# A change to a kernel

A Trainium2 kernel in raw Bass. Each change is traced through the code before it is run; then its result is given, and at the end why.

## The inputs

From the reference program:

~~~python
kernel_name = 'mk_gnn_resnorm_d4_gnn_r32_a80f78'
~~~

The reference program's inputs, by name, type and shape:

~~~text
x: float32 [3125, 128]
src: int32 [100000]
dst: int32 [100000]
edge_attr_64: float32 [100000, 64]
edge_weight: float32 [100000]
node_type_100: int32 [3125]
L0_gnn_Ws: float32 [5, 128, 128]
L0_gnn_bs: float32 [5, 128]
L1_gnn_W1: float32 [128, 128]
L1_gnn_as1: float32 [4, 32]
L1_gnn_ad1: float32 [4, 32]
L1_gnn_b1: float32 [128]
L1_gnn_W2: float32 [128, 128]
L1_gnn_as2: float32 [4, 32]
L1_gnn_ad2: float32 [4, 32]
L1_gnn_b2: float32 [128]
L1_gnn_W3: float32 [128, 128]
L1_gnn_as3: float32 [1, 128]
L1_gnn_ad3: float32 [1, 128]
L1_gnn_b3: float32 [128]
L2_gnn_emb: float32 [100, 128]
L2_gnn_Wd: float32 [64, 128]
L2_gnn_bd: float32 [128]
L2_gnn_Wc: float32 [256, 128]
L2_gnn_bc: float32 [128]
L3_gnn_W1: float32 [128, 128]
L3_gnn_b1: float32 [128]
L3_gnn_W2: float32 [128, 128]
L3_gnn_b2: float32 [128]
~~~

## The kernel

This version passes the check below. Parts that the changes do not touch are left out, as marked.

~~~python
from contextlib import ExitStack
import numpy as np
import concourse.bass as bass
from concourse import mybir
P = 128
N, E, D = 3125, 100000, 128
NB = -(-N // P)
NP_ = NB * P
T = 784
EP = P * T
SLOTS = 4
CT = 14
CT0 = 7
# ... lines 14 to 16 left out
GB = 3
NG = -(-NB // GB)
NL0 = 5
# ... lines 20 to 25 left out
CSCALE = 2.0 ** 40
GSZ, SSZ = 1904, 1904
PASSES = [dict(kind="first", H=0, RW=2 * D, W=D, CT=CT0)]
PASSES += [dict(kind="max", H=0, RW=D, W=D, CT=CT) for _ in range(NL0 - 1)]
PASSES += [dict(kind="gat", H=h, RW=D + 2 * h, W=D + 2 * h, CT=CT) for h in (4, 4)]
NPASS = len(PASSES)
for k, ps in enumerate(PASSES):
# ... lines 33 to 35 left out
    ps["chunk_base"] = SLOTS * ps["slot_base"]
CF = 8
# ... lines 38 to 43 stand in the diff
    ALU, ACT, AX = mybir.AluOpType, mybir.ActivationFunctionType, mybir.AxisListType
    ctx = ExitStack()
    with ctx:
        def sb(name, shape, dt=fp32):
            return ctx.enter_context(nc.sbuf_tensor(name, shape, dt))
        def sem(name):
            return ctx.enter_context(nc.semaphore(name))
        def dram(name, shape):
            return nc.dram_tensor(name, shape, fp32, kind="Internal").ap()
        table = {w: dram(f"table{w}", (NP_, w)) for w in (2 * D, D, D + 8)}
        runs = {w: dram(f"runs{w}", (EP, w)) for w in (D, D + 8)}
        adj = dram("adj", (NP_, NP_))
        runs_cf = dram("runs_cf", (EP, D))
        starts_ad = {h: dram(f"starts_ad{h}", (EP, h)) for h in (4,)}
        src_i = sb("src_i", [P, T + SLOTS * CT], i32)
# ... lines 59 to 62 left out
        idx = [sb(f"idx{b}", [P, CT], i32) for b in range(SLOTS)]
# ... lines 64 to 67 left out
        X = sb("X", [P, NB, D])
        XRES = sb("XRES", [P, NB, D])
        R = sb("R", [P, NB * (D + 8)])
        Hx = sb("Hx", [P, NB * (D + 8)])
        dst_i = Hx[:, 0:T].bitcast(i32)
        xT = sb("xT", [P, NP_])
        aggT = sb("aggT", [P, NP_])
        AGG = S_all[:, 0:NB * D].rearrange("p (b d) -> p b d", d=D)
        ad_e = sb("ad_e", [P, 4, NP_ // 4])
        ident = sb("ident", [P, P])
# ... lines 78 to 80 left out
        bias = sb("bias", [P, NDENSE, D])
# ... lines 82 to 92 left out
        ea_all = aux[:, 2 * CT0 * P:]
# ... lines 94 to 112 left out
        nodes = sb("nodes", [P, 16, NB])
        nodes_i = sb("nodes_i", [P, 3, NB], i32)
# ... lines 115 to 131 left out
        ec = sb("ec", [P, CT, 4])
        mbuf = sb("mbuf", [P, CT + 1, 4])
        mp = sb("mp", [P, CT, 4])
# ... lines 135 to 140 stand in the diff
        PS = ctx.enter_context(nc.psum_tensor("PS", [P, 8, 512], fp32))
        (N_CNT, N_END, N_START, N_DEG, N_HAS, N_DINV, N_P, N_T0, N_T1, N_FREE, N_HI, N_BLK) = range(12)
        (N_POS, N_MAX, N_ROW1, N_ROW2, N_NEG, N_SELF, N_INV, N_E1) = (N_CNT, N_END, N_START, N_P, N_T0, N_T1, N_FREE, N_HI)
# ... lines 144 to 172 left out
        x_ready = sem("x_ready")
        xT_ps = sem("xT_ps")
        xT_sb = sem("xT_sb")
        h_ps = sem("h_ps")
        h_sb = sem("h_sb")
        agg_ready = sem("agg_ready")
        aggT_ps = sem("aggT_ps")
        aggT_sb = sem("aggT_sb")
        table_stored = sem("table_stored")
        ad_scattered = sem("ad_scattered")
        ad_first = sem("ad_first")
        ad_loaded = sem("ad_loaded")
        idx_staged = [sem(f"idx_staged{b}") for b in range(SLOTS)]
# ... lines 186 to 201 left out
        fix_in = sem("fix_in")
        fix_arg = sem("fix_arg")
# ... lines 204 to 210 stand in the diff
        ln_std = sem("ln_std")
        item_idx = sem("item_idx")
# ... lines 213 to 244 left out
        acc_T = sem("acc_T")
        acc_used = sem("acc_used")
# ... lines 247 to 249 left out
        gcn_T = sem("gcn_T")
        gcn_out = sem("gcn_out")
        out_ready = sem("out_ready")
        out_stored = sem("out_stored")
        def rows(buf, w):
            return buf[:, 0:NB * w].rearrange("p (b w) -> p b w", w=w)
        def node_rows(ap):
# ... lines 257 to 262 stand in the diff
            return G[b][:, 0:ps["CT"] * ps["RW"]].rearrange("p (t w) -> p t w", w=ps["RW"])
        def s_rows(b, ps):
            return S[b][:, 0:ps["CT"] * ps["W"]].rearrange("p (t w) -> p t w", w=ps["W"])
        def s_cf(b):
            return S[b][:, CT0 * D:2 * CT0 * D].rearrange("p (t w) -> p t w", w=D)
        def ps_rows(bank, g, w):
            return PS[:, bank, 0:w * len(blocks(g))].rearrange("p (b w) -> p b w", w=w)
# ... lines 270 to 281 left out
            slot = adj_slot(q)[0]
            return (G_all, S_all)[slot // 2][:, (slot % 2) * NP_:(slot % 2 + 1) * NP_]
# ... lines 284 to 291 stand in the diff
        def _(sp):
            nonlocal N_SETUP
            def load(dst, src):
                nonlocal N_SETUP
                N_SETUP += 1
                sp.dma_start(dst, src).then_inc(setup_in, 16)
# ... lines 298 to 321 left out
            def load_ea(c, b):
                sp.dma_start(ea[b][:, :], ea_view[:, bass.ds(c * CT0 * NRBF, CT0 * NRBF)]).then_inc(ea_in[b], 16)
            for b in range(SLOTS):
                load_ea(b, b)
            sp.wait_ge(zero_ready, 1)
            for h in (4,):
                sp.dma_start(starts_ad[h].rearrange("(p t) h -> p (t h)", t=T), ad_e[:, :, :].rearrange("p h t -> p (h t)")[:, 0:T * h]).then_inc(zero_stored, 16)
            sp.wait_ge(emb_rows, 16 * NB)
            sp.dma_start(node_rows(table[2 * D])[:, :, D:2 * D], AGG[:, :, :]).then_inc(emb_stored, 16)
# ... lines 331 to 338 stand in the diff
                    sp.dma_start(R[:, 0:T * H], starts_ad[H].rearrange("(p t) h -> p (t h)", t=T)).then_inc(ad_loaded, 16)
                run_view = runs[w].rearrange("(p t) w -> p (t w)", t=T)
                cf_view = runs_cf.rearrange("(p t) w -> p (t w)", t=T)
                def store_block(item):
                    blk = sp.value_load(item_blk[0:1, bass.ds(item, 1)], min_val=0, max_val=NB - 1)
                    ends = sp.value_load(item_last[0:1, bass.ds(item, 1)], min_val=0, max_val=1)
                    sp.wait_ge(item_added, NBANK * item + NBANK)
                    sp.dma_start(adj.rearrange("(b p) d -> p b d", p=P)[:, :, bass.ds(blk * P, P)],
                                 counts.rearrange("p (b d) -> p b d", d=P), cond=ends).then_inc(item_stored, 16)
                def store(i, last=False):
                    for b in range(SLOTS):
# ... lines 350 to 352 left out
                        sp.wait_ge(chunk_done[b], base + i + 1)
                        sp.dma_start(run_view[:, bass.ds(c * ct * w, ct * w)], S[b][:, 0:ct * w]).then_inc(run_stored[b], 16)
                        if ps["kind"] == "first":
                            sp.dma_start(cf_view[:, bass.ds(c * ct * w, ct * w)], S[b][:, ct * w:2 * ct * w]).then_inc(run_stored[b], 16)
                        if ps["kind"] == "first":
                            if not last:
                                sp.wait_ge(ea_ps, c + 1)
                                load_ea(c + SLOTS, b)
                if k == 1:
                    sp.wait_ge(item_tab, 1)
                store(0)
# ... lines 364 to 369 stand in the diff
                    pass
                elif q < NB + 2:
                    sp.wait_ge(adj_used, q - 1)
                elif q < 2 * NB:
                    sp.wait_ge(pair_w, q - NB - 1)
                elif q < 2 * NB + SLOTS:
                    sp.wait_ge(pair_w, NB)
# ... lines 377 to 387 stand in the diff
            def link(ins):
                nonlocal count
                count += 1
                ins.then_inc(chain_g, 1)
                gp.wait_ge(chain_g, count)
# ... lines 393 to 400 left out
            C = D // 4
# ... lines 402 to 413 left out
            def gather(dst, src, ix, s):
                gp.indirect_dma_start(out=dst, out_offset=None, in_=src,
                                      in_offset=bass.IndirectOffsetOnAxis(ap=ix, axis=0)).then_inc(s, 16)
            gp.wait_ge(setup_in, 16 * N_SETUP)
            for b in range(NB):
                gather(AGG[:, b, :], A["L2_gnn_emb"], ztype[:, b:b + 1], emb_rows)
            gp.wait_ge(p_ready, 1)
            for b in range(NB):
                if b >= SLOTS:
                    gp.wait_ge(ends_used, b - SLOTS + 1)
                gather(G[b % SLOTS][:, 0:T].bitcast(i32), A["dst"].rearrange("(p t) -> p t", t=T),
                       nodes_i[:, 2, b:b + 1], ends_rows[b % SLOTS])
            gp.wait_ge(ends_used, NB)
# ... lines 427 to 444 stand in the diff
                        gr = g_rows(b, ps)
                        if not (first and k == 0):
                            gp.wait_ge(chunk_done[b], base + i)
                        gp.wait_ge(idx_staged[b], base + i + 1)
                        gp.sem_inc(go, 1)
# ... lines 450 to 455 left out
                n0 = k + (1 if k else 0)
                for b in range(SLOTS):
                    stored = 16 * (base + ps["ITER"] + PASSES[0]["ITER"])
                    gp.wait_ge(run_stored[b], stored)
                for r, fx in seams:
                    gather(fx[:, 0:w], r, edge_i[:, 0:1], fix_in)
                gp.wait_ge(fix_new, k + 1)
                for r, fx in seams:
                    gp.indirect_dma_start(out=r, out_offset=bass.IndirectOffsetOnAxis(ap=edge_i[:, 1:2], axis=0),
                                          in_=fx[:, 0:w], in_offset=None,
                                          bounds_check=EP - 1, oob_is_err=False).then_inc(fix_out, 16)
# ... lines 467 to 476 stand in the diff
                        for half, m in ((0, P), (1, NSLOT - P)):
                            gather(rows_a[2 * q + half][0:m, :].bitcast(i32), edges, edge_i[0:m, 3 + half:4 + half], item_rows)
                    nc.gpsimd.iota(iota_n, pattern=[[1, NP_]], base=0, channel_multiplier=0).then_inc(iota_ready, 1)
            gp.wait_ge(min_ready, 1)
            nc.gpsimd.memset(den_sum, 0.0).then_inc(den_clear, 1)
            gp.wait_ge(den_clear, 1)
            for m in range(NB):
                gp.wait_ge(pair_w, m + 1)
                if m:
                    gp.wait_ge(pair_den, m)
                nc.gpsimd.tensor_tensor(den_sum, den_sum, soft_w[m % 2], ALU.add).then_inc(pair_den, 1)
        @block.scalar
        def _(act):
# ... lines 490 to 493 left out
            def weight(dst, src):
# ... lines 495 to 497 left out
                nc.scalar.copy(dst, src).then_inc(w_sb, 1)
            for l in range(NL0):
                weight(WR[:, l, 0:D], PS[:, 4, 0:D])
            for j, h in enumerate((4, 4, 1)):
                weight(wT[:, :], PS[:, 4, 0:D])
# ... lines 503 to 528 stand in the diff
                        if kind == "first":
# ... lines 530 to 532 left out
                            for hf, m in ((0, 4), (1, 3)):
                                ins = nc.scalar.copy(eaT[0:NRBF, b % 2, hf * 512:hf * 512 + m * P], PS[0:NRBF, hf, 0:m * P])
                            ins.then_inc(ea_sb, 1)
                        if kind == "gat":
# ... lines 537 to 545 stand in the diff
                        chunk_work(i)
                i = ps["ITER"] - 1
                for b in range(SLOTS):
# ... lines 549 to 555 left out
                    if kind == "gat":
# ... lines 557 to 562 stand in the diff
                    nc.scalar.activation(EE[0:H, :, :], DD[0:H, :, :], ACT.Exp).then_inc(tail_exp, 1)
# ... lines 564 to 581 stand in the diff
            act.wait_ge(rows_sb, 2)
            hx = rows(Hx, WIDTH[GAT3])
            for m in range(NB):
# ... lines 585 to 589 left out
                nc.scalar.activation(soft_w[m % 2], dst_row[1], ACT.Exp, bias=nodes[:, N_NEG, m:m + 1]).then_inc(pair_exp, 1)
            act.wait_ge(pair_mm, NB)
            act.wait_ge(pair_max, NB)
# ... lines 593 to 607 stand in the diff
            pe.wait_ge(part_ready, 1)
            nc.tensor.matmul(PS[:, 5, 0:P], small[:, 1:2].to_broadcast([P, P]), ident[:, :], start=True, stop=True)
            nc.tensor.matmul(PS[:, 5, P:P + 1], shift[:, :], small[:, 1:2], start=True, stop=True).then_inc(part_rows, 1)
            pe.wait_ge(flag_ready, 1)
            nc.tensor.matmul(PS[:, 5, 2 * P:3 * P], small[:, 8:9].to_broadcast([P, P]), ident[:, :], start=True, stop=True).then_inc(flag_rows, 1)
# ... lines 613 to 627 left out
            nc.tensor.matmul(PS[:, 6, 0:NB], wrap[:, :], nd(N_T1), start=False, stop=True).then_inc(start_ps, 1)
# ... lines 629 to 637 stand in the diff
                        ins = nc.tensor.transpose(PS[:, g % 2, n * P:(n + 1) * P], src[:, b, :], ident[:, :])
                    ins.then_inc(xT_ps, 1)
# ... lines 640 to 642 left out
            def product(d, g):
                w = WIDTH[d]
                pe.wait_ge(xT_sb, NG * d + g + 1)
                if NG * d + g >= 2:
                    pe.wait_ge(h_sb, NG * d + g - 1)
# ... lines 648 to 652 left out
                ins.then_inc(h_ps, 1)
            for k, ps in enumerate(PASSES):
# ... lines 655 to 660 stand in the diff
                        for t in range(GE):
# ... lines 662 to 666 left out
                if kind_max(ps):
# ... lines 668 to 688 left out
                    if k > 1:
                        pe.wait_ge(h_sb, NG * (k + 1))
# ... lines 691 to 693 left out
                if kind == "first":
                    pe.wait_ge(h_sb, NG)
                    def filters(i, first=False):
                        for b in range(SLOTS):
# ... lines 698 to 701 left out
                            pe.sem_inc(go, 1)
# ... lines 703 to 734 left out
                if H:
                    nc.tensor.transpose(PS[:, 6, P:P + H], dV[0:H, 0:P], ident[0:H, 0:H])
                    ins = nc.tensor.transpose(PS[:, 6, 2 * P:2 * P + H], mV[0:H, 0:P], ident[0:H, 0:H])
# ... lines 738 to 752 stand in the diff
            pe.wait_ge(min_one, 1)
# ... lines 754 to 770 left out
            hx = rows(Hx, WIDTH[GAT3])
# ... lines 772 to 783 left out
            for g in range(NG):
                if g >= 2:
                    pe.wait_ge(acc_used, g - 1)
                for n, b in enumerate(blocks(g)):
                    ins = nc.tensor.transpose(PS[:, g % 2, n * P:(n + 1) * P], xT[:, b * P:(b + 1) * P], ident[:, :])
                ins.then_inc(acc_T, 1)
            dense(CF)
            for r in range(2):
                d = CF + 1 + r
                dense(d)
                pe.wait_ge(h_sb, NG * (d + 1))
# ... lines 795 to 803 left out
                pe.sem_inc(gcn_ps, 1)
                pe.wait_ge(gcn_sb, r + 1)
                for g in range(NG):
                    if g >= 2:
                        pe.wait_ge(gcn_out, r * NG + g - 1)
                    for n, b in enumerate(blocks(g)):
                        ins = nc.tensor.transpose(PS[:, g % 2, n * P:(n + 1) * P], xT[:, b * P:(b + 1) * P], ident[:, :])
                    ins.then_inc(gcn_T, 1)
                pe.wait_ge(gcn_out, (r + 1) * NG)
        @block.vector
        def _(dve):
            vec = nc.vector
            count = 0
            def link(ins):
                nonlocal count
                count += 1
                ins.then_inc(chain_v, 1)
                dve.wait_ge(chain_v, count)
            def tt(o, a, b, op):
                return vec.tensor_tensor(o, a, b, op)
            def ts(o, a, s1, s2, op0, op1=None):
                return vec.tensor_scalar(o, a, s1, s2, op0, op1) if op1 is not None else vec.tensor_scalar(o, a, s1, None, op0)
            link(vec.memset(ad_e[:, :, :], 0.0))
            vec.memset(src_i[:, T:T + SLOTS * CT], 0).then_inc(zero_ready, 1)
# ... lines 828 to 968 left out
            dve.wait_ge(hi_ps, 1)
# ... lines 970 to 1013 stand in the diff
                if H:
# ... lines 1015 to 1026 left out
                def one_hot(item, t):
                    ts(dst_hot[:, t, :], iota_n[:, 0:P], item_dst[:, t, bass.ds(item, 1)], CSCALE, ALU.is_equal, ALU.mult)
                    ts(src_hot[t], iota_n, item_src[:, t, bass.ds(item, 1)], None, ALU.is_equal).then_inc(hot_ready, 1)
                def add_bank(item, j):
                    n = min(512, NP_ - 512 * j)
                    own = counts[:, 512 * j:512 * j + n]
                    vec.scalar_tensor_tensor(own, own, item_keep[:, bass.ds(item, 1)], PS[:, j, 0:n], ALU.mult, ALU.add).then_inc(item_added, 1)
                def chunk(i, b, first):
# ... lines 1035 to 1048 left out
                    dve.wait_ge(gathered[b], ps["gath_base"] + 16 * ct * (i + 1))
# ... lines 1050 to 1098 left out
                    else:
# ... lines 1100 to 1118 left out
                        C = D // H
# ... lines 1120 to 1139 left out
                with dve.Fori(1, it) as i:
                    for b in range(SLOTS):
                        chunk(i, b, False)
                        if kind == "first":
                            dve.wait_ge(chunk_done[b], i + 1)
                            dve.sem_inc(filt_used, 1)
# ... lines 1146 to 1153 left out
                else:
# ... lines 1155 to 1158 left out
                    tt(DD[0:H, 1, :], prevm[0:H, :], mV[0:H, 1:P + 1], ALU.subtract).then_inc(tail_arg, 1)
# ... lines 1160 to 1172 left out
                else:
# ... lines 1174 to 1176 left out
                    tt(fxm[:, 1, 0:H], cm, fxm[:, 2, 0:H], ALU.subtract).then_inc(fix_arg, 1)
                    dve.wait_ge(fix_exp, k - 4)
                    hv = lambda a: a.rearrange("p (h c) -> p h c", h=H)
                    bc = lambda a: a.unsqueeze(2).to_broadcast([P, H, D // H])
                    link(tt(hv(FX[:, 0:D]), hv(FX[:, 0:D]), bc(fxe[:, 0, 0:H]), ALU.mult))
                    link(tt(hv(FX2[:, 0:D]), hv(PS[:, 6, 0:P]), bc(fxe[:, 1, 0:H]), ALU.mult))
                    link(tt(FX[:, 0:D], FX[:, 0:D], FX2[:, 0:D], ALU.add))
                    link(tt(FX[:, D:D + H], FX[:, D:D + H], fxe[:, 0, 0:H], ALU.mult))
# ... lines 1185 to 1233 stand in the diff
            vec.tensor_reduce(small[:, 20:21], a_s, AX.X, ALU.min).then_inc(min_ready, 1)
            dve.wait_ge(min_T, 1)
            vec.tensor_reduce(small[0:1, 21:22], PS[0:1, 7, 0:P], AX.X, ALU.min).then_inc(min_one, 1)
# ... lines 1237 to 1240 left out
            for m in range(NB):
                adj_wait(dve, m)
                vec.scalar_tensor_tensor(big_max, adj_tile(m), nodes[:, N_POS, m:m + 1], big_max, ALU.min, ALU.max).then_inc(adj_used, 1)
                dve.wait_ge(adj_used, m + 1)
            dve.sem_inc(max_ready, 1)
            for g in range(NG):
                bs = slice(blocks(g)[0], blocks(g)[-1] + 1)
                dve.wait_ge(max_T, g + 1)
                vec.tensor_reduce(nodes[:, N_MAX, bs], ps_rows(g % 2, g, D), AX.X, ALU.max).then_inc(max_used, 1)
# ... lines 1250 to 1256 left out
            vec.scalar_tensor_tensor(nd(N_ROW2), a_d, 0.2, nd(N_MAX), ALU.mult, ALU.subtract).then_inc(rows_ready, 1)
            link(tt(nd(N_E1), a_s, a_d, ALU.add))
            link(vec.scalar_tensor_tensor(nd(N_E1), nd(N_E1), 0.2, nd(N_E1), ALU.mult, ALU.max))
            tt(nd(N_SELF), nd(N_E1), nd(N_MAX), ALU.subtract).then_inc(self_arg, 1)
# ... lines 1261 to 1269 left out
            link(vec.scalar_tensor_tensor(nd(N_INV), PS[:, 7, 0:NB], 1.0 / CSCALE, nd(N_SELF), ALU.mult, ALU.add))
            link(ts(nd(N_INV), nd(N_INV), 1e-16, None, ALU.add))
# ... lines 1272 to 1309 stand in the diff
    def padded(a, n, fill=0):
# ... lines 1311 to 1325 left out
~~~

## The check

Each version is built for the chip and then run in the instruction-level simulator with its race detector on. The run must end, and the outputs must be finite and agree with the reference within bounds. A version can fail by a data race, a semaphore race, a deadlock, NaN or inf, wrong values, a read of memory that it has not written, or a refusal by the build. The simulator fills memory that was never written with NaN and refuses most reads of bytes that still belong to an earlier tile.

## Change 1, to the kernel above

~~~diff
--- before.py
+++ after.py
@@ -38,6 +38,7 @@
 NDENSE = 11
 DENSE_OF_PASS = [0, 1, 2, 3, 4, 5, 6]
 GAT3 = 7
+POST = [range(0, 4), range(4, 7), range(7, NG)]
 WIDTH = [D] * 5 + [D + 8, D + 8, D + 2] + [D] * 3
 def program(nc, A, out):
     fp32, i32, i16, bf16 = mybir.dt.float32, mybir.dt.int32, mybir.dt.int16, mybir.dt.bfloat16
@@ -135,6 +136,7 @@
         dc = sb("dc", [P, 2, CT, 4])
         pc = sb("pc", [P, 2, CT, 4])
         tmpr = sb("tmpr", [P, D])
+        tmpg = ea_all[:, 8 * NB * 4:8 * NB * 4 + GB * D].rearrange("p (b d) -> p b d", d=D)
         stats = ea_all[:, NP_ // 2:NP_ // 2 + 6 * NB].rearrange("p (b s) -> p b s", s=6)
         mv = sb("mv", [P, NB, 2])
         na = ea_all[:, 0:8 * NB * 4].rearrange("p (q n) -> p q n", q=8)
@@ -204,7 +206,9 @@
         fix_exp = sem("fix_exp")
         fix_new = sem("fix_new")
         fix_out = sem("fix_out")
-        end_in = sem("end_in")
+        end_in = [sem(f"end_in{g}") for g in range(NG)]
+        cf_in = sem("cf_in")
+        cf_ready = sem("cf_ready")
         post_arg = sem("post_arg")
         post_exp = sem("post_exp")
         ln_var = sem("ln_var")
@@ -257,6 +261,8 @@
             return ap.rearrange("(b p) w -> p b w", p=P)
         def blocks(g):
             return range(GB * g, min(NB, GB * g + GB))
+        def span(g):
+            return slice(blocks(g)[0], blocks(g)[-1] + 1)
         def src_of(d):
             return XRES if d in (0, 5, 8, 9) else X
         def g_rows(b, ps):
@@ -284,8 +290,6 @@
         def adj_wait(eng, q):
             slot, n = adj_slot(q)
             eng.wait_ge(adj_in[slot], 16 * n)
-        def end_gathers(k):
-            return 16 * NB * (k + 2)
         block = ctx.enter_context(nc.Block())
         N_SETUP = 0
         @block.sync
@@ -331,8 +335,9 @@
             for k, ps in enumerate(PASSES):
                 ct, w, H, base = ps["CT"], ps["W"], ps["H"], ps["slot_base"]
                 d = DENSE_OF_PASS[k]
-                sp.wait_ge(h_sb, NG * (d + 1))
-                sp.dma_start(node_rows(table[ps["RW"]])[:, :, 0:WIDTH[d]], rows(Hx, WIDTH[d])).then_inc(table_stored, 16)
+                for g in range(NG):
+                    sp.wait_ge(h_sb, NG * d + g + 1)
+                    sp.dma_start(node_rows(table[ps["RW"]])[:, span(g), 0:WIDTH[d]], rows(Hx, WIDTH[d])[:, span(g), :]).then_inc(table_stored, 16)
                 if H:
                     j = k - 5
                     sp.wait_ge(ad_scattered, 16 * NB * (j + 1))
@@ -364,6 +369,7 @@
                 with sp.Fori(1, ps["ITER"] - 1) as i:
                     store(i)
                 store(ps["ITER"] - 1, last=True)
+            n_out = 0
             sp.wait_ge(h_sb, NG * (GAT3 + 1))
             for q in range(4 * NB):
                 if q < 2:
@@ -377,11 +383,17 @@
                 else:
                     sp.wait_ge(adj_used, q - NB - SLOTS + 1)
                 sp.dma_start(adj_tile(q), adj[(q % NB) * P:(q % NB + 1) * P, :]).then_inc(adj_in[adj_slot(q)[0]], 16)
-            sp.wait_ge(out_ready, 1)
-            full = N // P
-            sp.dma_start(out[0:full * P, :].rearrange("(b p) d -> p b d", p=P), X[:, 0:full, :]).then_inc(out_stored, 16)
-            sp.dma_start(out[full * P:N, :], X[0:N - full * P, full, :]).then_inc(out_stored, 16)
-            sp.wait_ge(out_stored, 32)
+            for g in range(NG):
+                sp.wait_ge(out_ready, g + 1)
+                a, n = blocks(g)[0] * P, min(N - blocks(g)[0] * P, len(blocks(g)) * P)
+                full = n // P
+                if full:
+                    sp.dma_start(out[a:a + full * P, :].rearrange("(b p) d -> p b d", p=P), X[:, blocks(g)[0]:blocks(g)[0] + full, :]).then_inc(out_stored, 16)
+                    n_out += 1
+                if n % P:
+                    sp.dma_start(out[a + full * P:a + n, :], X[0:n % P, blocks(g)[0] + full, :]).then_inc(out_stored, 16)
+                    n_out += 1
+            sp.wait_ge(out_stored, 16 * n_out)
         @block.gpsimd
         def _(gp):
             count = 0
@@ -427,18 +439,19 @@
             gp.wait_ge(nodes_ready, 1)
             for k, ps in enumerate(PASSES):
                 ct, w, H, base, rw = ps["CT"], ps["W"], ps["H"], ps["slot_base"], ps["RW"]
-                gp.wait_ge(table_stored, 16 * (k + 1))
                 if k == 0:
                     gp.wait_ge(emb_stored, 16)
                 if H:
-                    j = k - 5
-                    gp.wait_ge(h_sb, NG * (DENSE_OF_PASS[k] + 1))
                     gp.wait_ge(zero_stored, 16)
                     hv = rows(Hx, rw)
                     for b in range(NB):
+                        if b % GB == 0:
+                            gp.wait_ge(h_sb, NG * DENSE_OF_PASS[k] + b // GB + 1)
                         gp.indirect_dma_start(out=starts_ad[H], out_offset=bass.IndirectOffsetOnAxis(ap=nodes_i[:, 1, b:b + 1], axis=0),
                                               in_=hv[:, b, D + H:D + 2 * H], in_offset=None,
                                               bounds_check=EP - 1, oob_is_err=False).then_inc(ad_scattered, 16)
+                gp.wait_ge(table_stored, 16 * NG * (k + 1))
+                if H:
                     gather(ad0[:, 0:rw], table[rw], edge_i[:, 2:3], ad_first)
                 def gathers(i, first=False):
                     for b in range(SLOTS):
@@ -467,10 +480,10 @@
                 gp.wait_ge(fix_out, 16 * (n0 + len(seams)))
                 rv = rows(R, w)
                 for b in range(NB):
-                    gather(rv[:, b, :], runs[w], nodes_i[:, 0, b:b + 1], end_in)
+                    gather(rv[:, b, :], runs[w], nodes_i[:, 0, b:b + 1], end_in[b // GB])
                 if k == 0:
                     for b in range(NB):
-                        gather(AGG[:, b, :], runs_cf, nodes_i[:, 0, b:b + 1], end_in)
+                        gather(AGG[:, b, :], runs_cf, nodes_i[:, 0, b:b + 1], cf_in)
                     gp.wait_ge(item_idx, 1)
                     for q, name in enumerate(("src", "dst")):
                         edges = A[name].rearrange("(g e) -> g e", e=GE * P)
@@ -503,26 +516,35 @@
                 weight(WR[:, 5 + j, D:D + 2 * h], PS[:, 4, 0:2 * h])
             act.wait_ge(deg_ready, 1)
             nc.scalar.activation(nd(N_T0), nd(N_T0), ACT.Sqrt).then_inc(dinv_root, 1)
-            def transposed(d, dst, ps_sem, sb_sem, n0):
-                for g in range(NG):
-                    m = P * len(blocks(g))
-                    act.wait_ge(ps_sem, n0 + g + 1)
-                    if g == 0 and d >= 1 and sb_sem is xT_sb:
-                        act.wait_ge(h_ps, NG * d)
-                    nc.scalar.copy(dst[:, GB * P * g:GB * P * g + m], PS[:, g % 2, 0:m]).then_inc(sb_sem, 1)
-            n_tail = n_fix = n_soft = n_post = n_ln = 0
-            def norm_root():
+            def transposed(dst, ps_sem, sb_sem, g, n0):
+                m = P * len(blocks(g))
+                act.wait_ge(ps_sem, n0 + g + 1)
+                if g == 0 and sb_sem is xT_sb and n0:
+                    act.wait_ge(h_ps, n0)
+                nc.scalar.copy(dst[:, GB * P * g:GB * P * g + m], PS[:, g % 2, 0:m]).then_inc(sb_sem, 1)
+            n_tail = n_fix = n_ln = 0
+            def norms(d=None):
                 nonlocal n_ln
-                n_ln += 1
-                act.wait_ge(ln_var, n_ln)
-                nc.scalar.activation(mv[:, :, 1], mv[:, :, 1], ACT.Sqrt).then_inc(ln_std, 1)
+                for g in range(NG + 1):
+                    if g < NG:
+                        act.wait_ge(ln_var, n_ln + g + 1)
+                        nc.scalar.activation(mv[:, span(g), 1], mv[:, span(g), 1], ACT.Sqrt).then_inc(ln_std, 1)
+                    if g and d is not None:
+                        transposed(xT, xT_ps, xT_sb, g - 1, NG * d)
+                n_ln += NG
+            def layer_function(f, k, g):
+                act.wait_ge(agg_ready, NG * (k if k < NL0 - 1 else k - 1) + g + 1)
+                nc.scalar.activation(X[:, span(g), :], X[:, span(g), :], f).then_inc(x_ready, 1)
+                transposed(xT, xT_ps, xT_sb, g, NG * (k + 1))
+            def stage(ct, i, b):
+                nc.scalar.copy(idx[b][:, 0:ct], src_i[:, bass.ds((i * SLOTS + b) * ct, ct)]).then_inc(idx_staged[b], 1)
+            for b in range(SLOTS):
+                stage(CT0, 0, b)
+            for g in range(NG):
+                transposed(xT, xT_ps, xT_sb, g, 0)
             for k, ps in enumerate(PASSES):
                 ct, H, base, kind = ps["CT"], ps["H"], ps["slot_base"], ps["kind"]
-                d = DENSE_OF_PASS[k]
-                transposed(d, xT, xT_ps, xT_sb, NG * d)
                 gbase = ps["gath_base"]
-                def stage(i, b):
-                    nc.scalar.copy(idx[b][:, 0:ct], src_i[:, bass.ds((i * SLOTS + b) * ct, ct)]).then_inc(idx_staged[b], 1)
                 def chunk_work(i):
                     for b in range(SLOTS):
                         c = i * SLOTS + b
@@ -537,9 +559,7 @@
                             act.wait_ge(soft_arg, (k - 5) * SLOTS * ps["ITER"] + c + 1)
                             nc.scalar.activation(pc[:, :, :, 0:H], dc[:, :, :, 0:H], ACT.Exp).then_inc(soft_exp, 1)
                         act.wait_ge(gathered[b], gbase + 16 * ct * (i + 1))
-                        stage(i + 1, b)
-                for b in range(SLOTS):
-                    stage(0, b)
+                        stage(ct, i + 1, b)
                 chunk_work(0)
                 if ps["ITER"] > 2:
                     with act.Fori(1, ps["ITER"] - 1) as i:
@@ -557,6 +577,8 @@
                         act.wait_ge(soft_arg, (k - 5) * SLOTS * ps["ITER"] + c + 1)
                         nc.scalar.activation(pc[:, :, :, 0:H], dc[:, :, :, 0:H], ACT.Exp).then_inc(soft_exp, 1)
                     act.wait_ge(gathered[b], gbase + 16 * ct * (i + 1))
+                    if k + 1 < NPASS:
+                        stage(PASSES[k + 1]["CT"], 0, b)
                 if kind == "gat":
                     n_tail += 1
                     act.wait_ge(tail_arg, n_tail)
@@ -564,18 +586,20 @@
                     n_fix += 1
                     act.wait_ge(fix_arg, n_fix)
                     nc.scalar.activation(fxe[:, :, 0:H], fxm[:, 0:2, 0:H], ACT.Exp).then_inc(fix_exp, 1)
-                    n_post += 1
-                    act.wait_ge(post_arg, n_post)
-                    nc.scalar.activation(na[:, 4:6, 0:NB * H], na[:, 2:4, 0:NB * H], ACT.Exp).then_inc(post_exp, 1)
-                if kind in ("first", "max") and k < NL0 - 1:
-                    n_post += 0
-                    act.wait_ge(agg_ready, k + 2)
-                    nc.scalar.activation(X[:, :, :], X[:, :, :], ACT.Silu).then_inc(x_ready, 1)
+                    for q, groups in enumerate(POST):
+                        act.wait_ge(post_arg, len(POST) * (k - 5) + q + 1)
+                        cs = slice(span(groups[0]).start * H, span(groups[-1]).stop * H)
+                        nc.scalar.activation(na[:, 4:6, cs], na[:, 2:4, cs], ACT.Exp).then_inc(post_exp, 1)
+                        for g in groups:
+                            layer_function(ACT.Relu, k, g)
+                elif k < NL0 - 1:
+                    for g in range(NG):
+                        layer_function(ACT.Silu, k, g)
+                else:
+                    norms(k + 1)
                 if k == 0:
-                    transposed(0, aggT, aggT_ps, aggT_sb, 0)
-                if k == 4:
-                    norm_root()
-            transposed(GAT3, xT, xT_ps, xT_sb, NG * GAT3)
+                    for g in range(NG):
+                        transposed(aggT, aggT_ps, aggT_sb, g, 0)
             for j in range(2):
                 act.wait_ge(rows_ps, j + 1)
                 nc.scalar.copy(dst_row[j], psum_row()).then_inc(rows_sb, 1)
@@ -593,15 +617,15 @@
             nc.scalar.copy(xT[:, :], psum_row()).then_inc(acc_sb, 1)
             act.wait_ge(self_arg, 1)
             nc.scalar.activation(nd(N_SELF), nd(N_SELF), ACT.Exp).then_inc(self_exp, 1)
-            norm_root()
-            transposed(CF, xT, xT_ps, xT_sb, NG * CF)
-            norm_root()
+            norms(CF)
+            norms(CF + 1)
             for r in range(2):
-                d = CF + 1 + r
-                transposed(d, xT, xT_ps, xT_sb, NG * d)
                 act.wait_ge(gcn_ps, r + 1)
                 nc.scalar.copy(xT[:, :], psum_row()).then_inc(gcn_sb, 1)
-            norm_root()
+                if r == 0:
+                    for g in range(NG):
+                        transposed(xT, xT_ps, xT_sb, g, NG * (CF + 2))
+            norms()
         @block.tensor
         def _(pe):
             pe.wait_ge(ready_const, 1)
@@ -629,9 +653,9 @@
             nc.tensor.matmul(PS[:, 5, 0:NB], ident[:, P - 1:P].to_broadcast([P, P]), nd(N_CNT), start=True, stop=True).then_inc(hi_ps, 1)
             def dense(d):
                 src, w = src_of(d), WIDTH[d]
-                if d:
-                    pe.wait_ge(x_ready, d)
                 for g in range(NG):
+                    if d:
+                        pe.wait_ge(x_ready, NG * (d - 1) + g + 1)
                     if g >= 2:
                         pe.wait_ge(xT_sb, NG * d + g - 1)
                     for n, b in enumerate(blocks(g)):
@@ -655,6 +679,14 @@
                 H, kind, w = ps["H"], ps["kind"], ps["W"]
                 dense(DENSE_OF_PASS[k])
                 if k == 1:
+                    pe.wait_ge(cf_ready, 1)
+                    for g in range(NG):
+                        if g >= 2:
+                            pe.wait_ge(aggT_sb, g - 1)
+                        for n, b in enumerate(blocks(g)):
+                            ins = nc.tensor.transpose(PS[:, g % 2, n * P:(n + 1) * P], AGG[:, b, :], ident[:, :])
+                        ins.then_inc(aggT_ps, 1)
+                    pe.wait_ge(aggT_sb, NG)
                     pe.wait_ge(h_sb, 2 * NG)
                     pe.wait_ge(item_f, 1)
                     for q in range(2):
@@ -738,15 +770,6 @@
                 ins.then_inc(tail_C, 1)
                 if kind == "max":
                     pe.wait_ge(item_added, NBANK * k * SLOTS * ps["ITER"])
-                if k == 0:
-                    pe.wait_ge(agg_ready, 1)
-                    for g in range(NG):
-                        if g >= 2:
-                            pe.wait_ge(aggT_sb, g - 1)
-                        for n, b in enumerate(blocks(g)):
-                            ins = nc.tensor.transpose(PS[:, g % 2, n * P:(n + 1) * P], AGG[:, b, :], ident[:, :])
-                        ins.then_inc(aggT_ps, 1)
-                    pe.wait_ge(aggT_sb, NG)
             dense(GAT3)
             pe.wait_ge(min_ready, 1)
             nc.tensor.transpose(PS[0:1, 7, 0:P], small[:, 20:21], ident[:, :]).then_inc(min_T, 1)
@@ -970,44 +993,51 @@
             item_list()
             has = nd(N_HAS).unsqueeze(2).to_broadcast([P, NB, D])
             n_ln = 0
-            def layer_norm(src, dst, done):
+            def layer_norm(src, dst, done, before=None, d=None):
                 nonlocal n_ln
-                n_ln += 1
-                for b in range(NB):
-                    ins = vec.bn_stats(stats[:, b, :], src[:, b, :])
-                link(ins)
-                for b in range(NB):
-                    ins = vec.bn_aggr(mv[:, b, :], stats[:, b, :])
-                link(ins)
-                ts(mv[:, :, 1], mv[:, :, 1], 1e-5, None, ALU.add).then_inc(ln_var, 1)
-                link(tt(src[:, :, :], src[:, :, :], mv[:, :, 0:1].to_broadcast([P, NB, D]), ALU.subtract))
-                dve.wait_ge(ln_std, n_ln)
-                link(vec.reciprocal(stats[:, :, 0], mv[:, :, 1]))
-                tt(dst[:, :, :], src[:, :, :], stats[:, :, 0:1].to_broadcast([P, NB, D]), ALU.mult).then_inc(done, 1)
-                return n_ln
-            def dense_out(d):
+                for g in range(NG + 2):
+                    if g < NG:
+                        if before:
+                            before(g)
+                        bs = span(g)
+                        for b in blocks(g):
+                            ins = vec.bn_stats(stats[:, b, :], src[:, b, :])
+                        link(ins)
+                        for b in blocks(g):
+                            ins = vec.bn_aggr(mv[:, b, :], stats[:, b, :])
+                        link(ins)
+                        ts(mv[:, bs, 1], mv[:, bs, 1], 1e-5, None, ALU.add).then_inc(ln_var, 1)
+                        link(tt(src[:, bs, :], src[:, bs, :], mv[:, bs, 0:1].to_broadcast([P, len(blocks(g)), D]), ALU.subtract))
+                    if 1 <= g <= NG:
+                        bs, n = span(g - 1), len(blocks(g - 1))
+                        dve.wait_ge(ln_std, n_ln + g)
+                        link(vec.reciprocal(stats[:, bs, 0], mv[:, bs, 1]))
+                        tt(dst[:, bs, :], src[:, bs, :], stats[:, bs, 0:1].to_broadcast([P, n, D]), ALU.mult).then_inc(done, 1)
+                    if g >= 2 and d is not None:
+                        dense_out(d, g - 2)
+                n_ln += NG
+            def dense_out(d, g):
                 hx = rows(Hx, WIDTH[d])
-                for g in range(NG):
-                    bs = blocks(g)
-                    dve.wait_ge(h_ps, NG * d + g + 1)
-                    p = ps_rows(2 + (NG * d + g) % 2, g, WIDTH[d])
-                    o = hx[:, bs[0]:bs[-1] + 1, :]
-                    if d in (5, 6, 7):
-                        ins = vec.tensor_copy(o, p)
-                    elif d >= 9:
-                        ins = tt(o, p, nodes[:, N_DINV, bs[0]:bs[-1] + 1].unsqueeze(2).to_broadcast([P, len(bs), D]), ALU.mult)
-                    else:
-                        ins = tt(o, p, bias[:, d:d + 1, :].to_broadcast([P, len(bs), D]), ALU.add)
-                    ins.then_inc(h_sb, 1)
+                bs = blocks(g)
+                dve.wait_ge(h_ps, NG * d + g + 1)
+                p = ps_rows(2 + (NG * d + g) % 2, g, WIDTH[d])
+                o = hx[:, span(g), :]
+                if d in (5, 6, 7):
+                    ins = vec.tensor_copy(o, p)
+                elif d >= 9:
+                    ins = tt(o, p, nodes[:, N_DINV, span(g)].unsqueeze(2).to_broadcast([P, len(bs), D]), ALU.mult)
+                else:
+                    ins = tt(o, p, bias[:, d:d + 1, :].to_broadcast([P, len(bs), D]), ALU.add)
+                ins.then_inc(h_sb, 1)
+            for g in range(NG):
+                dense_out(0, g)
             for k, ps in enumerate(PASSES):
                 kind, ct, w, H, rw, base = ps["kind"], ps["CT"], ps["W"], ps["H"], ps["RW"], ps["slot_base"]
                 it = ps["ITER"]
                 d = DENSE_OF_PASS[k]
-                if k >= 1:
-                    dve.wait_ge(table_stored, 16 * k)
-                    if k > 5:
-                        dve.wait_ge(ad_scattered, 16 * NB * (k - 5))
-                dense_out(d)
+                if k == 1:
+                    dve.wait_ge(cf_in, 16 * NB)
+                    tt(AGG[:, :, :], AGG[:, :, :], has, ALU.mult).then_inc(cf_ready, 1)
                 if k == 1:
                     dve.wait_ge(aggT_ps, NG)
                     staircase()
@@ -1185,49 +1215,65 @@
                     link(tt(FX2[:, D:D + H], PS[:, 6, P:P + H], fxe[:, 1, 0:H], ALU.mult))
                     link(tt(FX[:, D:D + H], FX[:, D:D + H], FX2[:, D:D + H], ALU.add))
                     vec.tensor_copy(fm, fxm[:, 2, 0:H]).then_inc(fix_new, 1)
-                dve.wait_ge(end_in, end_gathers(k))
+                dve.wait_ge(table_stored, 16 * NG * (k + 1))
+                if H:
+                    dve.wait_ge(ad_scattered, 16 * NB * (k - 4))
                 rv = rows(R, w)
-                if k == 0:
-                    tt(AGG[:, :, :], AGG[:, :, :], has, ALU.mult).then_inc(agg_ready, 1)
-                if kind in ("first", "max"):
-                    if k < NL0 - 1:
-                        tt(X[:, :, :], rv, has, ALU.mult).then_inc(agg_ready, 1)
-                    else:
-                        link(tt(X[:, :, :], rv, has, ALU.mult))
-                        link(tt(X[:, :, :], X[:, :, :], XRES[:, :, :], ALU.add))
-                        layer_norm(X, XRES, x_ready)
+                def arrived(g):
+                    dve.wait_ge(end_in[g], 16 * len(blocks(g)) * (k + 1))
+                def has_of(g):
+                    return has[:, span(g), :]
+                if k < NL0 - 1:
+                    for g in range(NG + 1):
+                        if g < NG:
+                            arrived(g)
+                            tt(X[:, span(g), :], rv[:, span(g), :], has_of(g), ALU.mult).then_inc(agg_ready, 1)
+                        if g:
+                            dense_out(k + 1, g - 1)
+                elif not H:
+                    def residual(g):
+                        arrived(g)
+                        link(tt(X[:, span(g), :], rv[:, span(g), :], has_of(g), ALU.mult))
+                        link(tt(X[:, span(g), :], X[:, span(g), :], XRES[:, span(g), :], ALU.add))
+                    layer_norm(X, XRES, x_ready, residual, k + 1)
                 else:
                     hx = rows(Hx, rw)
-                    nh = NB * H
-                    v3 = lambda q: na[:, q, 0:nh].rearrange("p (b h) -> p b h", h=H)
+                    v3 = lambda q, bs=slice(0, NB): na[:, q, bs.start * H:bs.stop * H].rearrange("p (b h) -> p b h", h=H)
+                    C = D // H
+                    v4d = lambda a: a.rearrange("p b (h c) -> p b h c", h=H)
                     hasH = nd(N_HAS).unsqueeze(2).to_broadcast([P, NB, H])
                     link(tt(v3(0), hx[:, :, D:D + H], hx[:, :, D + H:D + 2 * H], ALU.add))
                     link(vec.scalar_tensor_tensor(v3(1), v3(0), 0.2, v3(0), ALU.mult, ALU.max))
-                    link(tt(v3(6), rv[:, :, D + H:D + 2 * H], hasH, ALU.mult))
                     link(ts(v3(7), hasH, BIG, -BIG, ALU.mult, ALU.add))
-                    link(tt(v3(6), v3(6), v3(7), ALU.add))
-                    link(tt(v3(0), v3(6), v3(1), ALU.max))
-                    link(tt(v3(2), v3(6), v3(0), ALU.subtract))
-                    tt(v3(3), v3(1), v3(0), ALU.subtract).then_inc(post_arg, 1)
-                    dve.wait_ge(post_exp, k - 4)
-                    link(tt(v3(4), v3(4), hasH, ALU.mult))
-                    link(tt(v3(7), rv[:, :, D:D + H], v3(4), ALU.mult))
-                    link(tt(v3(7), v3(7), v3(5), ALU.add))
-                    link(ts(v3(7), v3(7), 1e-16, None, ALU.add))
-                    link(vec.reciprocal(v3(7), v3(7)))
-                    link(tt(v3(4), v3(4), v3(7), ALU.mult))
-                    link(tt(v3(5), v3(5), v3(7), ALU.mult))
-                    C = D // H
-                    v4d = lambda a: a.rearrange("p b (h c) -> p b h c", h=H)
-                    bc = lambda q: v3(q).unsqueeze(3).to_broadcast([P, NB, H, C])
-                    link(tt(v4d(X[:, :, :]), v4d(rv[:, :, 0:D]), bc(4), ALU.mult))
-                    link(tt(v4d(rv[:, :, 0:D]), v4d(hx[:, :, 0:D]), bc(5), ALU.mult))
-                    link(tt(X[:, :, :], X[:, :, :], rv[:, :, 0:D], ALU.add))
-                    link(tt(X[:, :, :], X[:, :, :], bias[:, d:d + 1, :].to_broadcast([P, NB, D]), ALU.add))
-                    ts(X[:, :, :], X[:, :, :], 0.0, None, ALU.max).then_inc(x_ready, 1)
-            dve.wait_ge(table_stored, 16 * NPASS)
-            dve.wait_ge(ad_scattered, 16 * NB * 2)
-            dense_out(GAT3)
+                    for q, groups in enumerate(POST):
+                        bs = slice(span(groups[0]).start, span(groups[-1]).stop)
+                        v = lambda q: v3(q, bs)
+                        hs = hasH[:, bs, :]
+                        for g in groups:
+                            arrived(g)
+                        link(tt(v(6), rv[:, bs, D + H:D + 2 * H], hs, ALU.mult))
+                        link(tt(v(6), v(6), v(7), ALU.add))
+                        link(tt(v(0), v(6), v(1), ALU.max))
+                        link(tt(v(2), v(6), v(0), ALU.subtract))
+                        tt(v(3), v(1), v(0), ALU.subtract).then_inc(post_arg, 1)
+                        dve.wait_ge(post_exp, len(POST) * (k - 5) + q + 1)
+                        link(tt(v(4), v(4), hs, ALU.mult))
+                        link(tt(v(7), rv[:, bs, D:D + H], v(4), ALU.mult))
+                        link(tt(v(7), v(7), v(5), ALU.add))
+                        link(ts(v(7), v(7), 1e-16, None, ALU.add))
+                        link(vec.reciprocal(v(7), v(7)))
+                        link(tt(v(4), v(4), v(7), ALU.mult))
+                        link(tt(v(5), v(5), v(7), ALU.mult))
+                        for g in groups:
+                            gs, n = span(g), len(blocks(g))
+                            bc = lambda q: v3(q, gs).unsqueeze(3).to_broadcast([P, n, H, C])
+                            tt(v4d(X[:, gs, :]), v4d(rv[:, gs, 0:D]), bc(4), ALU.mult)
+                            link(tt(v4d(tmpg[:, 0:n, :]), v4d(hx[:, gs, 0:D]), bc(5), ALU.mult))
+                            link(tt(X[:, gs, :], X[:, gs, :], tmpg[:, 0:n, :], ALU.add))
+                            tt(X[:, gs, :], X[:, gs, :], bias[:, k:k + 1, :].to_broadcast([P, n, D]), ALU.add).then_inc(agg_ready, 1)
+                            if g:
+                                dense_out(k + 1, g - 1)
+                    dense_out(k + 1, NG - 1)
             dve.wait_ge(h_sb, NG * (GAT3 + 1))
             hx = rows(Hx, WIDTH[GAT3])
             a_s, a_d = hx[:, :, D], hx[:, :, D + 1]
@@ -1272,38 +1318,38 @@
             link(vec.reciprocal(nd(N_INV), nd(N_INV)))
             link(tt(nd(N_SELF), nd(N_SELF), nd(N_INV), ALU.mult))
             link(ts(nd(N_INV), nd(N_INV), 1.0 / CSCALE, None, ALU.mult))
-            for g in range(NG):
-                bs = slice(blocks(g)[0], blocks(g)[-1] + 1)
-                nb = len(blocks(g))
-                dve.wait_ge(acc_T, g + 1)
-                tt(X[:, bs, :], ps_rows(g % 2, g, D), nodes[:, N_INV, bs].unsqueeze(2).to_broadcast([P, nb, D]), ALU.mult).then_inc(acc_used, 1)
             own = rows(R, D)
             link(tt(own, hx[:, :, 0:D], nd(N_SELF).unsqueeze(2).to_broadcast([P, NB, D]), ALU.mult))
-            dve.wait_ge(acc_used, NG)
-            link(tt(X[:, :, :], X[:, :, :], own, ALU.add))
-            link(tt(X[:, :, :], X[:, :, :], bias[:, GAT3:GAT3 + 1, :].to_broadcast([P, NB, D]), ALU.add))
-            link(tt(X[:, :, :], X[:, :, :], XRES[:, :, :], ALU.add))
-            layer_norm(X, XRES, x_ready)
-            dense_out(CF)
+            def attention_out(g):
+                bs, nb = span(g), len(blocks(g))
+                dve.wait_ge(acc_T, g + 1)
+                link(tt(X[:, bs, :], ps_rows(g % 2, g, D), nodes[:, N_INV, bs].unsqueeze(2).to_broadcast([P, nb, D]), ALU.mult))
+                dve.sem_inc(acc_used, 1)
+                link(tt(X[:, bs, :], X[:, bs, :], own[:, bs, :], ALU.add))
+                link(tt(X[:, bs, :], X[:, bs, :], bias[:, GAT3:GAT3 + 1, :].to_broadcast([P, nb, D]), ALU.add))
+                link(tt(X[:, bs, :], X[:, bs, :], XRES[:, bs, :], ALU.add))
+            layer_norm(X, XRES, x_ready, attention_out, CF)
             dve.wait_ge(h_sb, NG * (CF + 1))
-            link(tt(X[:, :, :], rows(Hx, D), XRES[:, :, :], ALU.add))
-            layer_norm(X, XRES, x_ready)
-            for r in range(2):
-                d = CF + 1 + r
-                dense_out(d)
-                hx = rows(Hx, D)
-                for g in range(NG):
-                    bs = slice(blocks(g)[0], blocks(g)[-1] + 1)
-                    nb = len(blocks(g))
-                    dve.wait_ge(gcn_T, r * NG + g + 1)
-                    link(vec.scalar_tensor_tensor(X[:, bs, :], ps_rows(g % 2, g, D), 1.0 / CSCALE, hx[:, bs, :], ALU.mult, ALU.add))
-                    link(tt(X[:, bs, :], X[:, bs, :], nodes[:, N_DINV, bs].unsqueeze(2).to_broadcast([P, nb, D]), ALU.mult))
-                    tt(X[:, bs, :], X[:, bs, :], bias[:, d:d + 1, :].to_broadcast([P, nb, D]), ALU.add).then_inc(gcn_out, 1)
-                dve.wait_ge(gcn_out, NG * (r + 1))
-                if r == 0:
-                    dve.sem_inc(x_ready, 1)
-            link(tt(XRES[:, :, :], X[:, :, :], XRES[:, :, :], ALU.add))
-            layer_norm(XRES, X, out_ready)
+            def gated_out(g):
+                link(tt(X[:, span(g), :], rows(Hx, D)[:, span(g), :], XRES[:, span(g), :], ALU.add))
+            layer_norm(X, XRES, x_ready, gated_out, CF + 1)
+            def gcn_sum(r, g):
+                d, bs, nb = CF + 1 + r, span(g), len(blocks(g))
+                dve.wait_ge(gcn_T, r * NG + g + 1)
+                link(vec.scalar_tensor_tensor(X[:, bs, :], ps_rows(g % 2, g, D), 1.0 / CSCALE, rows(Hx, D)[:, bs, :], ALU.mult, ALU.add))
+                link(tt(X[:, bs, :], X[:, bs, :], nodes[:, N_DINV, bs].unsqueeze(2).to_broadcast([P, nb, D]), ALU.mult))
+                tt(X[:, bs, :], X[:, bs, :], bias[:, d:d + 1, :].to_broadcast([P, nb, D]), ALU.add).then_inc(gcn_out, 1)
+            for g in range(NG):
+                gcn_sum(0, g)
+            dve.wait_ge(gcn_out, NG)
+            dve.sem_inc(x_ready, NG)
+            for g in range(NG):
+                dense_out(CF + 2, g)
+            def last_out(g):
+                gcn_sum(1, g)
+                dve.wait_ge(gcn_out, NG + g + 1)
+                link(tt(XRES[:, span(g), :], X[:, span(g), :], XRES[:, span(g), :], ALU.add))
+            layer_norm(XRES, X, out_ready, last_out)
 def kernel(**inputs):
     import concourse.bacc as bacc
     from concourse.bass_utils import run_bass_kernel_spmd
~~~

### Trace

1. The hunks in order.
- Constants: `POST` splits the nine groups (NB=25, GB=3, NG=9) into 0-3, 4-6 and 7-8.
- `tmpg` takes ea_all columns 800:1184.
- `end_in` becomes nine semaphores; `cf_in` and `cf_ready` are new.
- `span(g)` is added and `end_gathers` goes.
- SP: table stores per group, nine per pass on `table_stored`; output stores per group on `out_stored`.
- Pool: scatters gated by `h_sb` per group before the `table_stored` wait; end gathers on `end_in[b // GB]` and `cf_in`.
- ACT: `transposed` per group, `norms`, `layer_function`, idx staging for the next pass at the end of a pass.
- PE: `x_ready` per group in `dense`; the aggT transposes move to k==1 after `dense(1)`.
- DVE: `layer_norm` pipelined by group with `dense_out(d, g - 2)` inside; passes, GAT post, attention, gated and GCN parts by group.

2. Can the space and aliases of `tmpg` hurt? `na` is 0:800, `tmpg` 800:1184, `stats` 1600:1750, so these three are disjoint. `tmpg` is used only in passes 5 and 6, beside `na`. Any other users of ea_all in those passes would be in left-out lines. Its write comes before its read through `link(tt(v4d(tmpg...)))`.

3. Counts on the split semaphores. `end_in[g]` gets 3 gathers a pass, group 8 one; `arrived` waits `16 * len(blocks(g)) * (k + 1)`: 48 for group 0 at k=0, 112 for group 8 at k=6. Each is the full total, so no partial DMA count can meet it. `table_stored` reaches 144 per pass and is waited at 144(k+1), again the full total. `out_stored`: groups 0-7 are full (9 blocks of 128 = 384 rows each, N=3125), group 8 starts at 3072 with n=53, full=0, one partial store; n_out=9 and the wait is 144. All consistent.

4. Is Hx overwritten while a DMA reads it? `dense_out(k+1, ...)` now runs at the end of pass k. Before it stand `dve.wait_ge(table_stored, 16 * NG * (k + 1))` and, with H, `ad_scattered, 16 * NB * (k - 4)`: 400 for k=5, 800 for k=6. All readers have landed. At k=6 the new width is 130 against the old 136: writing group g-1 ends at column 390g, while unread group g+1 starts at 408(g+1). No overlap with data still needed.

5. Is R loaded for pass 5 while pass 4 reads it? SP waits `ad_scattered` 400, which needs `h_sb` 54, posted by `dense_out(5, 8)` after the linked `residual(8)`. Ordered.

6. idx staging: the last trip waits `gathered[b]` for that trip, then stages slot b for the next pass. One stage per trip in all, the same running count `base + i + 1`. The first stage follows `deg_ready`; what that implies for src_i's load goes through left-out lines, though Pool's gathers of dst stand behind `setup_in`.

7. cf path: gathers into AGG follow `run_stored`; DVE waits `cf_in` 400, posts `cf_ready`; PE, after `dense(1)`, waits it. Banks 0 and 1 are free since `product(1, 8)` waits `xT_sb` 18. DVE waits `aggT_ps` 9 before `staircase()`, and its chunks in S come later. ACT reaches the aggT copies after its nine Silu groups. No cycle.

8. Does the interleave in passes 0-3 hang? At DVE trip g=1: `agg_ready` 2 is posted, then `dense_out(1, 0)` waits `h_ps` 10. ACT does Silu 0, copies transpose 0, then Silu 1; PE passes `x_ready` 2, transposes 1. The product call sites are in left-out 640-642; one group behind the transposes, product 0 follows. At g=9 `dense_out(1, 8)` needs only the tail product. Runs.

9. GAT post: at q=1, g=4, `agg_ready` for group 4 precedes `dense_out(k+1, 3)`; ACT has its exp and then Relu 4. `agg_ready` index: k=5 gives 9*4+g+1, matching 36 earlier increments; k=6 gives 45+g+1. `x_ready` before dense(7) totals 63, before dense(8) needs 64 on. Correct.

10. The norm at k=4: trip 2 posts `ln_var` 3, `x_ready` for group 1, then `dense_out(5, 0)`. PE is already in `dense(5)`, since pass 4's PE work is complete. ACT sits at transposed(0) or (1), both reachable. Runs.

11. The attention norm, `layer_norm(X, XRES, x_ready, attention_out, CF)`. Is PE in `dense(8)` when DVE needs it? PE runs first:
`for g in range(NG): if g >= 2: pe.wait_ge(acc_used, g - 1)` with nine `acc_T` groups, and only after the whole loop `dense(CF)`. The diff leaves this loop alone.
- Start: PE transposes groups 0 and 1, `acc_T`=2, and waits `acc_used` 1.
- DVE trip 0: `attention_out(0)`, `acc_used`=1, `ln_var` 10. PE does group 2.
- DVE trip 1: `attention_out(1)`, `acc_used`=2, then ln_std 10, `x_ready` 64. PE does group 3.
- DVE trip 2: `attention_out(2)`, `acc_used`=3, `ln_var` 12, `x_ready` 65, then `dense_out(8, 0)`, which waits `h_ps` NG*8+0+1=73. PE does group 4 (needs 3), then waits at group 5 for `acc_used` 4.

12. Can anything release either? `h_ps` stands at 72 after `dense(7)`; the 73rd comes from `product(8, 0)`, behind the acc loop in PE's program. `acc_used` 4 comes only from `attention_out(3)` in DVE trip 3, behind the blocked wait. The old code read all nine acc groups before any of dense(8), so nothing closed this loop. ACT is in `norms(CF)`, at `transposed` group 0, waiting `xT_ps` 73, also PE work. No engine holds an increment of `acc_used` besides DVE. The cycle is independent of timing.

13. The rest. The gated norm meets PE already in `dense(9)`, after `h_sb` 81 has been reached. `last_out` passes no d, so DVE never waits on a dense product there; PE's gcn loop waits `gcn_out` NG+g-1, which `gcn_sum` gives. `sem_inc(x_ready, NG)` follows `gcn_out` 9. These close. A bank 0 hazard also lurks between acc group 8 and dense(8)'s first transpose, whose `x_ready` no longer implies that all acc groups were read, but that point is never reached.

14. Weighing: no certain fault appears in the seven passes on the printed lines. The cycle between DVE at `h_ps` 73 and PE at `acc_used` 4 holds on every schedule. The forecast is a hang in the attention layer's norm.

Verdict before the run: it deadlocks (chance of passing: 3 in 100).

### Result

The version deadlocked.

~~~text
DeadlockException: Deadlock detected!
simulate(): machine quiescent with 39 timeline(s) still parked — deadlock:
  core 0 I-12712: parked on SemWait { wait: SyncWait { sync_type: semaphore, id: 231, ant_name: Some("acc_used"), wait_mode: sem_ge_imm, wait_value: Some(4), wait_reg: None }, receive_overhead_ns: 29 }
  core 0 I-22447
~~~

## Trying a fix

Steps 11 and 12 found this fault. The message's `acc_used` wait with value 4 is PE's wait at group 5 of the acc loop, while DVE waits in `dense_out(8, 0)` for `h_ps` 73. The message is cut after I-22447, so DVE's own line is not visible.

~~~diff
--- before.py
+++ after.py
@@ -1321,9 +1321,11 @@
             own = rows(R, D)
             link(tt(own, hx[:, :, 0:D], nd(N_SELF).unsqueeze(2).to_broadcast([P, NB, D]), ALU.mult))
-            def attention_out(g):
+            for g in range(NG):
                 bs, nb = span(g), len(blocks(g))
                 dve.wait_ge(acc_T, g + 1)
                 link(tt(X[:, bs, :], ps_rows(g % 2, g, D), nodes[:, N_INV, bs].unsqueeze(2).to_broadcast([P, nb, D]), ALU.mult))
                 dve.sem_inc(acc_used, 1)
+            def attention_out(g):
+                bs, nb = span(g), len(blocks(g))
                 link(tt(X[:, bs, :], X[:, bs, :], own[:, bs, :], ALU.add))
                 link(tt(X[:, bs, :], X[:, bs, :], bias[:, GAT3:GAT3 + 1, :].to_broadcast([P, nb, D]), ALU.add))
~~~

DVE now reads all nine acc groups before `layer_norm`, so PE leaves its loop and enters `dense(CF)`. `x_ready` 64 then follows `acc_used` 9, which also closes the bank 0 hazard of step 13. Counts and space stay unchanged, and the adds remain pipelined by group. The risk is a fault in the gated or GCN parts, which the deadlock hid; their printed counts close. Chance of passing: 84 in 100.

The patched version passed the check.

The run confirms the cure in the simulator; the patched version was not run on a chip. All nine acc groups are read before the norm, so the bank 0 hazard of step 13, and the like one in bank 1, close too. Given up is the interleaving of these PSUM reads and their scaling with the norm; `dense_out` stays interleaved.

## Why change 1 failed

Each engine runs its own program in order, so waits that form a cycle across those programs hang on every schedule; this comes from the code, and a chip would hang as well. Before the change, DVE read all nine groups before its norm and `dense_out(CF)`, so PE could always finish its acc loop and enter `dense(CF)`.

The trace in hindsight. The forecast was right; steps 11 and 12 decided it, and their counts hold. Step 3 is false in "9 blocks of 128 = 384 rows each": a full group has 3 blocks; its n_out of 9 and wait of 144 stand. Step 12 saw ACT blocked but did not note what follows: with `dense_out` merely moved behind the norm, ACT at `xT_ps` 73 would leave DVE at `ln_std` 12 in trip 3, with `acc_used` 4 while PE needs 5 for group 6 (not run). The patched version avoids this as well, since PE's acc loop no longer depends on the norm. Steps 2, 6 and 8 leaned on left-out lines; the pass of the patched version settles their doubts for the simulator only.

To carry over. When a consumer loop is split by group and later work is interleaved into it, list what the producing engine's own program must finish before the increment that the interleaved wait needs. None of it may wait for something that the consumer does only after that wait. Do the same for every engine between them. The producer need not be interleaved too: here it was enough that DVE gives all nine `acc_used` increments before its norm, and so before its first wait on `dense(CF)`, be it direct or through ACT's `ln_std`.
